# A change to a kernel

A Trainium2 kernel in raw Bass. Each change is traced through the code before it is run; then its result is given, and at the end why.

## The inputs

From the reference program:

~~~python
kernel_name = 'mk_adaln_ffn_d2_seqx_r4_a8d453'
~~~

The reference program's inputs, by name, type and shape:

~~~text
x: float32 [16, 256, 256]
cond_1024: float32 [16, 256]
L0_cond_router_W: float32 [512, 8]
L0_cond_router_bias: float32 [8]
L0_cond_w1: float32 [256, 512]
L0_cond_w3: float32 [256, 512]
L0_cond_w2: float32 [512, 256]
L0_cond_W1e: float32 [8, 256, 256]
L0_cond_W2e: float32 [8, 256, 256]
L0_ffn_gamma: float32 [256]
L0_ffn_beta: float32 [256]
L0_ffn_w_q: float32 [2048, 256]
L0_ffn_keys: float32 [8, 64, 2, 128]
L0_ffn_key_in: float32 [4096, 256]
L0_ffn_key_out: float32 [4096, 256]
L1_cond_Wx: float32 [256, 1024]
L1_cond_Wh: float32 [256, 1024]
L1_cond_b: float32 [1024]
L1_ffn_ln1_g: float32 [256]
L1_ffn_ln1_b: float32 [256]
L1_ffn_w_qkv: float32 [256, 768]
L1_ffn_b_qkv: float32 [768]
L1_ffn_w_o: float32 [256, 256]
L1_ffn_b_o: float32 [256]
L1_ffn_ln2_g: float32 [256]
L1_ffn_ln2_b: float32 [256]
L1_ffn_gate_w: float32 [256, 8]
L1_ffn_gate_b: float32 [8]
L1_ffn_W1: float32 [8, 256, 1024]
L1_ffn_b1: float32 [8, 1024]
L1_ffn_W2: float32 [8, 1024, 256]
L1_ffn_b2: float32 [8, 256]
~~~

## The kernel

This version passes the check below. Parts that the changes do not touch are left out, as marked.

~~~python
import concourse.bass as bass
from concourse import mybir
from contextlib import ExitStack
NB, T, D = 16, 256, 256
N = NB * T
class Arena:
    def __init__(self, t, words):
        self.t, self.words, self.at = t, words, 0
    def take(self, *dims, dt=None):
        n = 1
        for d in dims:
            n *= d
        half = dt is not None and mybir.dt.size(dt) == 2
        w = (n + 1) // 2 if half else n
        w = (w + 7) // 8 * 8
        v = self.t[:, self.at:self.at + w]
        self.at += w
        assert self.at <= self.words, (self.at, self.words)
        if dt is not None:
            v = v.bitcast(dt)
        v = v[:, 0:n]
        if len(dims) == 2:
            v = v.rearrange("p (a b) -> p a b", a=dims[0])
        elif len(dims) == 3:
            v = v.rearrange("p (a b c) -> p a b c", a=dims[0], b=dims[1])
        elif len(dims) == 4:
            v = v.rearrange("p (a b c d) -> p a b c d", a=dims[0], b=dims[1], c=dims[2])
        return v
# ... lines 29 to 34 left out
def build(nc, I, out):
    f32, f16, bf16, u32 = mybir.dt.float32, mybir.dt.float16, mybir.dt.bfloat16, mybir.dt.uint32
    ALU, ACT, AX = mybir.AluOpType, mybir.ActivationFunctionType, mybir.AxisListType
    WORDS = 53200
    ctx = ExitStack()
    with ctx:
        s = Sems(nc, ctx)
        arena = Arena(ctx.enter_context(nc.sbuf_tensor("arena", [128, WORDS], f32)), WORDS)
        ps = ctx.enter_context(nc.psum_tensor("ps", [128, 4096], f32))
# ... lines 44 to 48 left out
        take = arena.take
        def take_at(at, *dims, dt=None):
            keep, arena.at = arena.at, at
            v = take(*dims, dt=dt)
            arena.at = keep
            return v
        def bank(b, n=1):
            return ps[:, 512 * b:512 * (b + n)]
        def flat(v):
            return v.rearrange("p a b -> p (a b)")
        def stage_end(e, k):
            e.drain().then_inc(s["stage"], 1)
            e.wait_ge(s["stage"], 5 * k)
        ident, iota8, epst = take(128), take(8), take(1)
# ... lines 63 to 65 left out
        route_at = arena.at
        slot, g12, eid = take(2, 32, dt=u32), take(2, 32), take(72, dt=u32)
        tok, dst, sel = take(72, dt=u32), take(72, dt=u32), take(2, 72)
        base = arena.at
        io8_32 = iota8.unsqueeze(1).to_broadcast([128, 32, 8])
        def assign_vector(e, d, k, o1, o2, oo, cum, tot, pre_, cnt8, cntu, nb8, end8, cmp_, sf, eidf):
# ... lines 72 to 86 left out
            e.tensor_scalar(cntu, cntu, 7, None, ALU.logical_shift_right).then_inc(d, 1)
# ... lines 88 to 125 left out
        def invert_start_vector(e, d, k, v0, bu, bf):
# ... lines 127 to 130 left out
            e.tensor_scalar(bu[:, 1], sl_, 7, None, ALU.logical_shift_right).then_inc(iv, 1)
# ... lines 132 to 175 left out
        after_a = arena.at
        xT, axs_, sh = take(2, N), take(32, 256), take(32, 256)
        w1, w3, w2 = take(2, 512), take(2, 512), take(4, 256)
        we_at = arena.at
# ... lines 180 to 186 left out
        a_oh = take_at(after_a + 8192, 4, 128, 16, dt=f16)
        a_bk = take_at(after_a + 16384 + 14 * 256, 4 * 2 * 72 * 16, dt=f16).rearrange("p (g v n c) -> p g v n c", g=4, v=2, n=72)
        arena.at = base
# ... lines 190 to 192 left out
        i8 = take(32, 8, dt=u32)
        r_one = [take(32, 8) for _ in range(3)]
        r_tab = [take(32, 8), take(32, 8), take(32, 8), take(8), take(8, dt=u32), take(8), take(8), take(72, 8),
                 take(2, 32), take(72)]
        dn, fl, rr = take(32), take(32), take(32)
        a_bu, a_bf, a_w, a_pad = take(2, 64, dt=u32), take(2, 64, dt=f16), take(3, 72), take(72)
        assert arena.at <= after_a
        ya = [take_at(after_a + 8192 + 512 * i, 2, 256) for i in range(16)]
        ya += [take_at(we_at + 512 * i, 2, 256) for i in range(16)]
        ya4 = [take_at(after_a + 8192 + 2048 * i, 8, 256) for i in range(4)] + [take_at(we_at + 2048 * i, 8, 256) for i in range(4)]
        arena.at = WORDS - 256
# ... lines 204 to 230 left out
        def shared_scalar(e, n):
# ... lines 232 to 237 left out
            for j in range(2):
# ... lines 239 to 241 left out
                e.activation(sh[:, 4 * n + 2 * j:4 * n + 2 * j + 2, :], bank(4 + j).rearrange("p (a b) -> p a b", a=2),
                             ACT.Copy).then_inc(s["sh_cp"], 1)
# ... lines 244 to 251 left out
        def expert_head_tensor(e, n):
# ... lines 253 to 255 left out
            e.transpose(bank(n % 2)[:, 0:128], axs[n % NXA][:, 0:128], ident)
            e.transpose(bank(n % 2)[:, 128:256], axs[n % NXA][:, 128:256], ident).then_inc(s["a_tr"], 1)
# ... lines 258 to 277 left out
        def expert_head_scalar(e, n):
# ... lines 279 to 282 left out
            e.activation(ahb[i], bank(i)[:, 0:256].rearrange("p (a b) -> p a b", a=2), ACT.Copy).then_inc(s["a_hb"], 1)
# ... lines 284 to 329 left out
        def combine_tensor(e, n):
            e.wait_ge(s["cb"], 8 * n + 8)
            for c in range(2):
                if n:
                    e.wait_ge(s["cx"], 2 * n - 1 + c)
                for j in range(4):
                    m = e.transpose(bank(6 + c)[:, 128 * j:128 * j + 128], sh[:, 4 * n + j, 128 * c:128 * c + 128], ident)
                m.then_inc(s["c_tr"], 1)
        def combine_scalar(e, n):
            for c in range(2):
                e.wait_ge(s["c_tr"], 2 * n + c + 1)
                e.activation(xcT[:, c, 512 * n:512 * n + 512], bank(6 + c), ACT.Copy, scale=1.0 / 3.0
# ... lines 342 to 397 left out
        def moe1_vector(e):
            rd = s["rd"]
            e.memset(epst, 1e-5).then_inc(s["ones"], 1)
# ... lines 401 to 435 left out
            e.reciprocal(rr, rr).then_inc(rd, 1)
# ... lines 437 to 478 left out
            for c in range(2):
                e.bn_aggr(mv0[:, c, :], flat(st[:, c])).then_inc(s["bn"], 1)
# ... lines 481 to 489 left out
        def moe1_sync(e):
            e.dma_start(ident, I["ident"]).then_inc(s["rw"], 16)
# ... lines 492 to 523 left out
        wq, kT, Wh = take_at(after_a, 16, 256), take_at(after_a + 4096, 16, 64), take_at(WORDS - 2304, 2, 1024)
        kin, kout = take_at(after_a + 8192, 32 * 2 * 128).rearrange("p (k j d) -> p k j d", k=2, j=32), \
            take_at(after_a + 16384, 32, 256)
        arena.at = WORDS - 7744
# ... lines 528 to 542 left out
        def prep_scalar(e):
            e.wait_ge(s["ones"], 1)
            e.wait_ge(s["ab"], 1)
            e.activation(a_, mv[:, :, 1], ACT.Sqrt, bias=epst).then_inc(s["a_sq"], 1)
        def prep_vector(e):
# ... lines 548 to 550 left out
            e.reciprocal(a_, a_).then_inc(ab, 1)
# ... lines 552 to 574 left out
        arena.at = after_a
        G = [take(32, 128), take(32, 128)]
        assert arena.at == after_a + 8192
        arena.at = after_a + 24576
# ... lines 579 to 582 left out
        S8, I8, T16 = take(16, 8), take(16, 8, dt=u32), take(2, 8, 8, dt=f16)
        sc, pk = take(8, 8), take(8, 8, dt=u32)
        ab, abf = take(2, 64, dt=u32), take(2, 64, dt=f16)
# ... lines 586 to 593 left out
        gtc, mm2 = take_at(route_at, 320), take_at(route_at + 320, 128)
        assert route_at + 448 <= base
        assert arena.at <= WORDS - 7744, arena.at - WORDS + 7744
        NBLK = 32
# ... lines 598 to 610 left out
        def gdense_scalar(e, blk, jp):
            e.wait_ge(s["gd"], 16 * blk + jp + 1)
            if blk >= 2:
                e.wait_ge(s["om"], 16 * (blk - 2) + jp + 1)
            e.activation(G[blk % 2][:, 2 * jp:2 * jp + 2, :], bank(2 + jp % 2)[:, 0:256].rearrange("p (a b) -> p a b", a=2),
                         ACT.Gelu).then_inc(s["G"], 1)
        def sim_norm_scalar(e, blk):
            if blk:
                e.wait_ge(s["sim"], 2 * blk)
            for c in range(2):
                a = e.activation(xn[:, c, :], xcT[:, c, 128 * blk:128 * blk + 128], ACT.Identity, bias=b_[:, c:c + 1],
                                 scale=a_[:, c:c + 1])
# ... lines 623 to 666 left out
        def split_vector(e, blk):
            tk, k = s["tk"], 20 * blk
            e.wait_ge(tk, k + 7)
            e.tensor_scalar(ab[:, 0], pk.rearrange("p a b -> p (a b)"), 3, None, ALU.logical_shift_right)
# ... lines 671 to 680 left out
        def rows_vector(e, blk):
# ... lines 682 to 697 left out
            e.reciprocal(ss, ss).then_inc(tk, 1)
# ... lines 699 to 704 left out
        def topk_scalar(e, blk):
            e.wait_ge(s["tk"], 20 * blk + 8)
            e.activation(es, es, ACT.Exp).then_inc(s["es"], 1)
        def ztrans_tensor(e, blk):
# ... lines 709 to 711 left out
            for i in range(3):
                m = e.transpose(bank(1)[:, 128 * i:128 * i + 128], Z[:, i].rearrange("p a b -> p (a b)"), ident)
            m.then_inc(s["z_tr"], 1)
        def ztrans_scalar(e, blk):
# ... lines 716 to 719 left out
            e.activation(R16[0:64, 0:3], tp[0:64, :, 0:64], ACT.Copy)
            e.activation(R16[64:128, 0:3], tp[64:128, :, 64:128], ACT.Copy).then_inc(s["zr"], 1)
# ... lines 722 to 759 left out
        def outmm_tensor(e, blk, jp):
# ... lines 761 to 766 left out
            m.then_inc(s["om"], 1)
        def x1_vector(e, blk):
            bb = blk % 2
            e.wait_ge(s["om"], 16 * blk + 16)
# ... lines 771 to 775 left out
        def x1_sync(e, blk):
# ... lines 777 to 779 left out
            if blk + 2 < NBLK:
                e.dma_start(xr[:, bb, :], I["xtb"][blk + 2]).then_inc(s[f"xr{bb}"], 16)
        def x1_tensor(e, blk):
            e.wait_ge(s["x1"], blk + 1)
            if blk + 3 < NBLK:
                e.wait_ge(s["tk"], 20 * (blk + 3) + 3)
            e.transpose(bank(1)[:, 0:128], x1[:, blk % 2, 0:128], ident)
            e.transpose(bank(1)[:, 128:256], x1[:, blk % 2, 128:256], ident).then_inc(s["x1tr"], 1)
        def x1_scalar(e, blk):
            e.wait_ge(s["x1tr"], blk + 1)
            e.activation(xcT[:, :, 128 * blk:128 * blk + 128], bank(1)[:, 0:256].rearrange("p (a b) -> p a b", a=2),
                         ACT.Copy).then_inc(s["x1T"], 1)
# ... lines 792 to 811 left out
        def step_tensor(e, t):
            e.wait_ge(s["seed"], t + 1)
            if t:
                e.wait_ge(s["lv"], 4 * t)
# ... lines 816 to 821 left out
        def seed_scalar(e, t):
# ... lines 823 to 825 left out
            e.activation(gate_ps, xWl[:, t % 8], ACT.Copy).then_inc(s["seed"], 1)
        def gates_scalar(e, t):
            e.wait_ge(s["st"], t + 1)
            e.activation(gtc[:, 0:256], gate_ps, ACT.Tanh, scale=0.5).then_inc(s["gt"], 1)
        def cell_scalar(e, t):
            e.wait_ge(s["lv"], 4 * t + 2)
            e.activation(th, gtc[:, 256:320], ACT.Tanh, scale=0.5).then_inc(s["th"], 1)
        def cell_vector(e, t):
            lv = s["lv"]
            e.wait_ge(s["gt"], t + 1)
            e.scalar_tensor_tensor(mm2, gtc[:, 0:128], 1.0, gtc[:, 192:320], ALU.add, ALU.mult).then_inc(lv, 1)
            e.wait_ge(lv, 4 * t + 1)
            e.scalar_tensor_tensor(gtc[:, 256:320], mm2[:, 64:128], 0.5, mm2[:, 0:64], ALU.mult, ALU.add).then_inc(lv, 1)
        def hidden_vector(e, t):
            lv = s["lv"]
            e.wait_ge(s["th"], t + 1)
            e.scalar_tensor_tensor(hs_, gtc[:, 128:192], 1.0, th, ALU.add, ALU.mult).then_inc(lv, 1)
            e.wait_ge(lv, 4 * t + 3)
            e.transpose(xcT[:, :, 16 * t:16 * t + 32], hs_).then_inc(lv, 1)
# ... lines 845 to 847 left out
        def seed_of(i, k):
            t = 8 * i - 15 + k
            return range(t, t + 1) if 0 <= t < 8 * NBLK else ()
        def peer_tensor(e):
# ... lines 852 to 854 left out
            e.matmul(gate_ps, ident, Kc[:, 0, 0:256], start=True, stop=True).then_inc(s["g_on"], 1)
            for i in range(-3, NBLK):
                past, mid, more = i >= 1, 0 <= i + 1 < NBLK, 0 <= i + 2 < NBLK
                for jp in range(16):
# ... lines 859 to 868 left out
                        wgroup_tensor(e, i + 1, jp // 4)
                    if past and jp == 6:
                        x1_tensor(e, i - 1)
                    if past and jp == 7:
                        xw_tensor(e, i - 1, 0)
                    if past and jp == 10:
                        xw_tensor(e, i - 1, 1)
                    if more and jp == 14:
                        ztrans_tensor(e, i + 2)
                    if jp == 15 and i + 3 < NBLK:
                        sim_tensor(e, i + 3, 0)
            x1_tensor(e, NBLK - 1)
            xw_tensor(e, NBLK - 1, 0)
            xw_tensor(e, NBLK - 1, 1)
# ... lines 883 to 888 stand in the diff
            for i in range(-3, NBLK):
                past, mid, more = i >= 1, 0 <= i + 1 < NBLK, 0 <= i + 2 < NBLK
                for k in range(8):
                    for t in step_of(i, k):
                        gates_scalar(e, t)
                    for t in seed_of(i, k):
                        seed_scalar(e, t)
                    for t in step_of(i, k):
                        cell_scalar(e, t)
                    if more:
                        gdense_scalar(e, i + 2, 2 * k)
                    if past and k == 3:
                        x1_scalar(e, i - 1)
                    if more and k == 7:
                        ztrans_scalar(e, i + 2)
                    if more:
                        gdense_scalar(e, i + 2, 2 * k + 1)
                    if more and k == 5:
                        topk_scalar(e, i + 2)
                    if k == 6 and i + 3 < NBLK:
                        sim_norm_scalar(e, i + 3)
            x1_scalar(e, NBLK - 1)
            for k in range(16):
                for t in step_of(NBLK, k):
                    gates_scalar(e, t)
                for t in seed_of(NBLK, k):
# ... lines 915 to 920 stand in the diff
                for k in range(8):
                    for t in step_of(i, k):
                        cell_vector(e, t)
                    if more:
                        if k in (1, 2):
                            place_vector(e, b, 4 * k - 4, 4 * k - 2)
                        elif k == 3:
                            pairs_vector(e, b)
                        elif k == 4:
                            best2_vector(e, b, 0, 4)
                        elif k == 5:
                            split_vector(e, b)
                        elif k == 6:
                            match_vector(e, b)
# ... lines 935 to 944 left out
                    if more:
# ... lines 946 to 948 left out
                        elif k == 1:
                            place_vector(e, b, 2, 4)
                        elif k == 2:
                            place_vector(e, b, 6, 16)
                        elif k == 4:
                            best2_vector(e, b, 4, 8)
                            place2_vector(e, b)
                        elif k == 6:
                            rows_vector(e, b)
                        elif k == 7:
                            ztrans_vector(e, b)
                            onehot_vector(e, b, 0)
            xw_vector(e, NBLK - 1)
            for k in range(16):
# ... lines 963 to 968 stand in the diff
            for blk in range(NBLK):
                x1_sync(e, blk)
                xw_sync(e, blk)
        arena.at = after_a
        hall = take(32, 258)
        hx = hall[:, :, 0:256]
        lnp = take(4, 2)
        qkv_at = arena.at
        wqkv, wo = take(2, 768), take(2, 256)
        bqk, hm = take(4), take(3, 2)
        bv, bo = take(256), take(256)
        gw, gb_ = take(2, 8), take(8)
        mm8, ii8 = take(32, 8), take(32, 8, dt=u32)
# ... lines 982 to 988 stand in the diff
        h1T = take(2, 256)
        KA = [[take(2, 256) for _ in range(2)] for _ in range(3)]
        QA = [[take(2, 256) for _ in range(2)] for _ in range(3)]
        VA = take(3, 2, 16, 32)
        mx = [take(2, 2, 8) for _ in range(2)]
        nmT = [take(512) for _ in range(2)]
        PT = [take(4, 512) for _ in range(2)]
        OT = [take(4, 256) for _ in range(2)]
        rs = take(32)
        on, oT = take(2, 256), take(2, 256)
        h2 = take(2, 256)
        NXB = 4
        xb = [take(256) for _ in range(NXB)]
        dd = take(32)
        assert arena.at <= WORDS - 10240
        ROW = (16, 0)
        SLOTS = 86
        EARLY = {11 + 4 * i: (1, 3 + i) for i in range(5)}
        EARLY.update({31 + 4 * i: (0, i) for i in range(4)})
        EARLY.update({47: (0, 4), 55: (0, 5), 71: (0, 6)})
        def at(t, o):
# ... lines 1010 to 1043 stand in the diff
                m = 2 * q + j
                x = e.tensor_scalar(xh[:, j], hx[:, m], mv1[:, m, 0:1], rstd[:, m:m + 1], ALU.subtract, ALU.mult)
            x.then_inc(s["p_xh"], 1)
            e.wait_ge(s["p_xh"], q + 1)
            for m in (2 * q, 2 * q + 1):
                x = e.tensor_tensor(hx[:, m], hx[:, m], bo, ALU.add)
            x.then_inc(s["p_hb"], 1)
        def h1_tensor(e, q, b):
            e.wait_ge(s["p_xh"], q + 1)
            for c in range(2):
                for j in range(2):
                    m = e.transpose(bank(b)[:, 256 * c + 128 * j:256 * c + 128 * j + 128], xh[:, j, 128 * c:128 * c + 128], ident)
            m.then_inc(s["p_tr"], 1)
        def h1_scalar(e, q, b):
# ... lines 1058 to 1060 left out
            for c in range(2):
                a = e.activation(h1T[:, c], bank(b)[:, 256 * c:256 * c + 256], ACT.Identity, bias=lnp[:, 1, c:c + 1],
                                 scale=lnp[:, 0, c:c + 1])
            a.then_inc(s["p_h1"], 1)
        def proj_tensor(e, c, b, done):
            for k in range(2):
                m = e.matmul(bank(b)[:, 0:256], wqkv[:, k, 128 * c:128 * c + 128], h1T[:, k], start=(k == 0), stop=(k == 1))
            m.then_inc(s[done], 1)
        def k0_scalar(e, q):
# ... lines 1070 to 1072 left out
            for v in range(2):
                a = e.activation(KA[q % 3][v][:, 0], bank(0)[:, 0:256], ACT.Identity, bias=kbs[:, v, 0:1], scale=hm[:, 0, v:v + 1])
# ... lines 1075 to 1082 left out
        def q0_scalar(e, q):
# ... lines 1084 to 1086 left out
            for v in range(2):
                a = e.activation(QA[q % 3][v][:, 0], bank(0)[:, 0:256], ACT.Identity, bias=qbs[:, v, 0:1], scale=hm[:, 2, v:v + 1])
            a.then_inc(s["p_ea"], 1)
        def q1_vector(e, q):
            e.wait_ge(s["p_mm"], 4 * q + 4)
            if q >= 3:
                e.wait_ge(s["s2"], 4 * q - 8)
            for v in range(2):
                x = e.tensor_scalar(QA[q % 3][v][:, 1], bank(1)[:, 0:256], hm[:, 2, v:v + 1], qbs[:, v, 1:2], ALU.mult, ALU.add)
            x.then_inc(s["p_ev"], 1)
        def v_tensor(e, j, b):
            for k in range(2):
                m = e.matmul(bank(b)[:, 0:256], h1T[:, k, 128 * j:128 * j + 128], wqkv[:, k, 512:768], start=(k == 0),
                             stop=(k == 1))
# ... lines 1101 to 1106 stand in the diff
                            bv.rearrange("p (h d) -> p h d", h=16), ALU.add).then_inc(s["p_vv"], 1)
        def rows_tensor(e, i):
            q, g = i // 4, i % 4
            v, c = g // 2, g % 2
            if g == 0:
                e.wait_ge(s["p_ea"], 2 * q + 2)
                e.wait_ge(s["p_ev"], 2 * q + 2)
            for qb in range(2):
                for j in range(4):
                    m = e.matmul(bank(j)[:, 256 * qb:256 * qb + 256], QA[q % 3][v][32 * j:32 * j + 32, c, 128 * qb:128 * qb + 128],
                                 KA[q % 3][v][32 * j:32 * j + 32, c, :], start=True, stop=True)
            m.then_inc(s["s1"], 1)
        def maxima_vector(e, i, j, n):
            q, g = i // 4, i % 4
# ... lines 1121 to 1128 left out
        def max_tensor(e, q):
            e.wait_ge(s["r1"], 12 * q + 12)
            for c in range(2):
                for qb in range(2):
                    m = e.transpose(bank(5)[0:8, 256 * c + 128 * qb:256 * c + 128 * qb + 128], mx[q % 2][:, qb, c], ident)
            m.then_inc(s["tm"], 1)
        def max_scalar(e, q):
# ... lines 1136 to 1138 left out
            e.activation(nmT[q % 2][0:8], bank(5)[0:8], ACT.Copy).then_inc(s["nmv"], 1)
# ... lines 1140 to 1155 left out
        def exp_scalar(e, i):
# ... lines 1157 to 1160 left out
            e.activation(p[:, 0], bank(4), ACT.Exp).then_inc(s["ex"], 1)
            e.activation(p[:, 1], bank(5), ACT.Exp).then_inc(s["ex"], 1)
            e.activation(p[:, 2:4], bank(6, 2).rearrange("p (j n) -> p j n", j=2), ACT.Exp).then_inc(s["ex"], 1)
        def values_tensor(e, i):
# ... lines 1165 to 1169 left out
            for kc in range(2):
                for j in range(4):
                    m = e.matmul(bank(4)[32 * j:32 * j + 32, 0:256], VA[:, q % 3, kc, 8 * c + 2 * j + v],
                                 PT[i % 2][:, j, 256 * kc:256 * kc + 256], start=(kc == 0), stop=(kc == 1))
            m.then_inc(s["vm"], 1)
        def values_scalar(e, i):
# ... lines 1176 to 1179 left out
            e.activation(OT[q % 2][:, g], bank(4)[:, 0:256], ACT.Copy).then_inc(s["ot"], 1)
        def back_tensor(e, q):
            e.wait_ge(s["ot"], 4 * q + 4)
            for qb in range(2):
                for g in range(4):
                    m = e.transpose(bank(5 + qb)[:, 128 * g:128 * g + 128], OT[q % 2][:, g, 128 * qb:128 * qb + 128], ident)
            m.then_inc(s["tb"], 1)
        def back_vector(e, q):
            e.wait_ge(s["tb"], q + 1)
            ob = bank(5, 2).rearrange("p (n d) -> p n d", d=32)
            e.reciprocal(rs, ob[:, :, 16]).then_inc(s["po_rs"], 1)
# ... lines 1191 to 1199 left out
        def oT_tensor(e, q):
            e.wait_ge(s["po_on"], q + 1)
            for c in range(2):
                for j in range(2):
                    m = e.transpose(bank(6)[:, 256 * c + 128 * j:256 * c + 128 * j + 128], on[:, j, 128 * c:128 * c + 128], ident)
# ... lines 1205 to 1213 left out
                for k in range(2):
                    m = e.matmul(bank(0)[:, 256 * j:256 * j + 256], oT[:, k, 128 * j:128 * j + 128], wo[:, k],
                                 start=(k == 0), stop=(k == 1))
            m.then_inc(s["po_wo"], 1)
        def res_vector(e, q):
            e.wait_ge(s["po_wo"], q + 1)
            e.wait_ge(s["p_hb"], q + 1)
            for j in range(2):
                m = 2 * q + j
                e.tensor_tensor(hx[:, m], bank(0)[:, 256 * j:256 * j + 256], hx[:, m], ALU.add).then_inc(s["po_h"], 1)
        def norm2_vector(e, q):
            for m in (2 * q, 2 * q + 1):
                e.wait_ge(s["po_h"], m + 1)
                e.bn_stats(stt6[:, m], hx[:, m]).then_inc(s["po_bs"], 1)
# ... lines 1228 to 1245 stand in the diff
            x.then_inc(s["po_xn"], 1)
        def h2_tensor(e, q):
            e.wait_ge(s["po_xn"], q + 1)
            for c in range(2):
                for j in range(2):
                    m = e.transpose(bank(0)[:, 256 * c + 128 * j:256 * c + 128 * j + 128],
                                    hx[:, 2 * q + j, 128 * c:128 * c + 128], ident)
            m.then_inc(s["po_t2"], 1)
        def h2_scalar(e, q):
            e.wait_ge(s["po_t2"], q + 1)
            if q:
                e.wait_ge(s["po_gm"], q)
            for c in range(2):
                a = e.activation(h2[:, c], bank(0)[:, 256 * c:256 * c + 256], ACT.Identity, bias=lnp[:, 3, c:c + 1],
                                 scale=lnp[:, 2, c:c + 1])
# ... lines 1261 to 1283 left out
        def weight_scalar(e, q):
            e.wait_ge(s["po_dd"], 4 * q + 1)
            d_ = dd[:, 2 * q:2 * q + 2]
            e.activation(d_, d_, ACT.Exp).then_inc(s["po_de"], 1)
        def weight_vector(e, q):
# ... lines 1289 to 1292 left out
            e.reciprocal(g1, g1).then_inc(s["po_dd"], 1)
# ... lines 1294 to 1300 left out
        def early_sync(e, v, x, rows):
            if v == 0:
                e.wait_ge(s["n1_cp"], 32)
                if x >= 4:
                    e.wait_ge(s["nrow"], rows)
            w, name, done = ((Wr1, "W1", "ew1"), (Wr2, "W2", "ew2"))[v]
            e.dma_start(w[:, x], I[name][:, x].rearrange("p a b -> p (a b)")).then_inc(s[done], 16)
# ... lines 1308 to 1335 left out
        def free_high_tensor(e, t):
            i, iv = batch(t - 1, 9), batch(t - 1, 10)
            if i is not None:
                e.wait_ge(s["ex"], 3 * i + 3)
            if iv is not None:
                e.wait_ge(s["ot"], iv + 1)
            for q in at(t - 1, 0):
                e.wait_ge(s["p_h1"], q + 1)
            for q in at(t - 1, 20):
                e.wait_ge(s["po_lg"], q + 1)
            for q in at(t - 1, 14):
                e.wait_ge(s["po_on"], q + 1)
            for q in at(t - 1, 7):
                e.wait_ge(s["nmv"], q + 1)
# ... lines 1350 to 1370 stand in the diff
                free_high_tensor(e, t)
                if i2 is not None:
                    cols_tensor(e, i2)
                free_low_tensor(e, t)
                if i1 is not None:
                    rows_tensor(e, i1)
                if iv is not None:
                    if i2 is not None:
                        e.wait_ge(s["ex"], 3 * i2 + 1)
                    values_tensor(e, iv)
                for q in at(t, 0):
                    if i2 is not None:
                        e.wait_ge(s["ex"], 3 * i2 + 2)
                    h1_tensor(e, q, 5)
# ... lines 1385 to 1416 left out
                        e.wait_ge(s["ex"], 3 * i2 + 2)
                    max_tensor(e, q)
                for q in at(t, 15):
                    if i2 is not None:
                        e.wait_ge(s["ex"], 3 * i2 + 3)
                    oT_tensor(e, q)
                for q in at(t, 19):
                    if i1 is not None:
                        e.wait_ge(s["r1"], 3 * i1 + 1)
                    h2_tensor(e, q)
                for q in at(t, 3):
                    if i1 is not None:
                        e.wait_ge(s["r1"], 3 * i1 + 2)
                    v_tensor(e, 1, 1)
# ... lines 1431 to 1436 stand in the diff
                i2, iv = batch(t, 9), batch(t, 10)
                if i2 is not None:
                    exp_scalar(e, i2)
                if iv is not None:
                    values_scalar(e, iv)
                for q in at(t, 0):
# ... lines 1443 to 1450 stand in the diff
                    max_scalar(e, q)
                for q in at(t, 24):
                    weight_scalar(e, q)
                for q in at(t, 19):
# ... lines 1455 to 1462 stand in the diff
                e.tensor_scalar(qbs[:, v], bqk[:, 0:2], hm[:, 2, v:v + 1], None, ALU.mult).then_inc(s["a_cst"], 1)
# ... lines 1464 to 1469 stand in the diff
                    norm2_vector(e, q)
                if i1 is not None:
                    maxima_vector(e, i1, 0, 1)
                    maxima_vector(e, i1, 1, 1)
                for q in at(t, 14):
                    back_vector(e, q)
                if i1 is not None:
                    maxima_vector(e, i1, 2, 2)
                for q in at(t, 20):
                    gate_vector(e, q)
                for q in at(t, 16):
                    res_vector(e, q)
                for q in at(t, 1):
                    k1_vector(e, q)
                    v_vector(e, q, 0, 2)
                for q in at(t, 2):
                    q1_vector(e, q)
                for q in at(t, 15):
                    oT_vector(e, q)
                for q in at(t, 3):
                    v_vector(e, q, 1, 1)
                for q in at(t, 24):
                    weight_vector(e, q)
                for q in at(t, 23):
# ... lines 1494 to 1505 stand in the diff
                    if q:
                        xh_gpsimd(e, q)
        def attn_sync(e):
            for i in range(2):
                e.wait_ge(s[f"x1s{i}"], 16 * NBLK // 2)
            for t in range(SLOTS):
                for q in at(t, 7):
                    max_sync(e, q)
                if t in EARLY:
                    early_sync(e, *EARLY[t], 32 + 32 * len([u for u in range(t) for q in at(u, 25)]))
                for q in at(t, 25):
                    rows_store_sync(e, q)
                for q in at(t, 13):
                    xb_load_sync(e, q)
                for q in at(t, 18):
                    xb_store_sync(e, q)
            for i in range(NXB):
# ... lines 1523 to 1528 stand in the diff
            e.dma_start(gb_, I["gate_b"]).then_inc(s["atw"], 16)
            e.dma_start(xnd[N:N + 128], I["zrow"]).then_inc(s["nrow"], 16)
            e.dma_start(x2d[N:N + 128], I["zrow"][:, 0:256]).then_inc(s["nrow"], 16)
        arena.at = m2_at
        ii8f = take(32, 8)
        q_one = [take(32, 8), take(32, 8), take(32, 8)]
        q_tab = [take(32, 8), take(32, 8), take(32, 8), take(8), take(8, dt=u32), take(8), take(8), take(72, 8),
                 take(2, 32), take(72)]
        q_bu, q_bf, q_w = take(2, 64, dt=u32), take(2, 64, dt=f16), take(3, 72)
        q_oh, q_bk = take(4, 128, 16, dt=f16), take(4 * 2 * 72 * 16, dt=f16).rearrange("p (g v n c) -> p g v n c", g=4, v=2, n=72)
        assert arena.at <= WORDS - 16384
        NX = 4
        arena.at = qkv_at
# ... lines 1542 to 1545 left out
        assert arena.at <= qkv_at + 2048
        arena.at = m2_at
# ... lines 1548 to 1552 left out
        assert arena.at <= WORDS - 16384
        def xs_count(n):
            return 16 * uses(NBK, n % NX, 8) + 16 * (n // NX + 1)
        def route_tensor(e):
            assign_tensor(e, s["qd"], 3, q_one[2])
            for g in range(4):
                invert_tensor(e, 24, g, 5, q_oh, q_bk)
        def route_scalar(e):
            e.dma_start(b1, I["b1"]).then_inc(s["eb"], 16)
        def route_vector(e):
            d = s["qd"]
            e.wait_ge(s["po_tp"], 32)
            e.tensor_copy(ii8f, ii8).then_inc(d, 1)
            e.wait_ge(d, 1)
            e.tensor_tensor(q_one[0], ii8f[:, :, 0:1].to_broadcast([128, 32, 8]), io8_32, ALU.is_equal).then_inc(d, 1)
            e.tensor_tensor(q_one[1], ii8f[:, :, 1:2].to_broadcast([128, 32, 8]), io8_32, ALU.is_equal).then_inc(d, 1)
            assign_vector(e, d, 3, *q_one, *q_tab)
            invert_start_vector(e, d, 3, 24, q_bu, q_bf)
            for g in range(4):
                invert_vector(e, 24, g, q_bf, q_oh, q_bk)
            invert_end_vector(e, 24, 5, q_w)
            e.wait_ge(s["iv"], 44)
            e.tensor_copy(tok, q_w[:, 0]).then_inc(s["iv"], 1)
        def route_sync(e):
            e.dma_start(Wr1[:, 7], I["W1"][:, 7].rearrange("p a b -> p (a b)")).then_inc(s["ew1"], 16)
            for x in range(3):
                e.dma_start(Wr2[:, x], I["W2"][:, x].rearrange("p a b -> p (a b)")).then_inc(s["ew2"], 16)
        reg = {}
        def head_tensor(e, n):
# ... lines 1582 to 1585 left out
            e.transpose(bank(i)[:, 0:128], xs[n % NX][:, 0:128], ident)
            e.transpose(bank(i)[:, 128:256], xs[n % NX][:, 128:256], ident).then_inc(s["a_tr"], 1)
# ... lines 1588 to 1621 left out
        def head_scalar(e, n):
# ... lines 1623 to 1626 left out
            for c in range(2):
                a = e.activation(hb[i][:, c], bank(i)[:, 128 * c:128 * c + 128], ACT.Identity, bias=lnp[:, 3, c:c + 1],
                                 scale=lnp[:, 2, c:c + 1])
            a.then_inc(s["a_hb"], 1)
        def w2_scalar(e, n):
# ... lines 1632 to 1634 left out
            e.activation(Wb2[n % 2].rearrange("p a b -> p (a b)").unsqueeze(1), Wr2[:, bass.ds(r, 1)], ACT.Copy
                         ).then_inc(s["a_w2"], 1)
        def up_scalar(e, n):
# ... lines 1638 to 1642 left out
            for g in range(4):
                a = e.activation(hid[i][:, 4 + g], bank(3 + 2 * i)[:, 128 * g:128 * g + 128], ACT.Relu,
                                 bias=bb1[i][:, 4 + g:5 + g])
# ... lines 1646 to 1723 left out
                if n + NX < NBK:
                    xs_load_gpsimd(e, n + NX)
        def moe2_sync(e):
            e.dma_start(b2r, I["b2"]).then_inc(s["eb"], 16)
            e.wait_ge(s["acc"], 16 * NBK)
            to = out.rearrange("b t d -> (b t d)").rearrange("(g p n) -> g p n", g=4, p=128)
            fr = x2d[0:N].rearrange("t d -> (t d)").rearrange("(g p n) -> g p n", g=4, p=128)
            for g in range(4):
                e.dma_start(to[g], fr[g]).then_inc(s["out"], 16)
            e.wait_ge(s["out"], 64)
        def tensor(e):
            moe1_tensor(e)
            stage_end(e, 1)
            prep_tensor(e)
# ... lines 1738 to 1750 stand in the diff
            stage_end(e, 1)
            prep_vector(e)
            stage_end(e, 2)
            e.memset(gtc, 0.0)
# ... lines 1755 to 1767 stand in the diff
            stage_end(e, 1)
            prep_scalar(e)
# ... lines 1770 to 1792 stand in the diff
            stage_end(e, 1)
            prep_sync(e)
            stage_end(e, 2)
# ... lines 1796 to 1808 stand in the diff
        block.vector(vector)
        block.scalar(scalar)
        block.gpsimd(gpsimd)
        block.sync(sync)
def layout(i):
    import numpy as np
    def kp(a, k):
        return np.ascontiguousarray(a.reshape(k, 128, *a.shape[1:]).swapaxes(0, 1))
    def rep(a):
        return np.ascontiguousarray(np.broadcast_to(a.reshape(1, -1), (128, a.size)))
    def by_unit(a):
        return np.ascontiguousarray(a.reshape(a.shape[0], 4, 4, 64).swapaxes(1, 2)).reshape(a.shape[0], 1024)
    own = (np.arange(128)[:, None] // 16 % 2 == np.arange(2)[None, :]).astype(np.float32)
    aux = (np.arange(128)[:, None] % 32 == np.array([[16, 0]])).astype(np.float32)
# ... lines 1823 to 1826 left out
    d = {
# ... lines 1828 to 1856 left out
        "ident": np.eye(128, dtype=np.float32),
# ... lines 1858 to 1883 left out
~~~

## The check

Each version is built for the chip and then run in the instruction-level simulator with its race detector on. The run must end, and the outputs must be finite and agree with the reference within bounds. A version can fail by a data race, a semaphore race, a deadlock, NaN or inf, wrong values, a read of memory that it has not written, or a refusal by the build. The simulator fills memory that was never written with NaN and refuses most reads of bytes that still belong to an earlier tile.

## Change 1, to the kernel above

~~~diff
--- before.py
+++ after.py
@@ -883,6 +883,7 @@
             for k in range(16):
                 for t in step_of(NBLK, k):
                     step_tensor(e, t)
+                norm1_tensor(e, 2 * k, 2 + k % 4)
         def peer_scalar(e):
             e.wait_ge(s["ab"], 5)
             e.wait_ge(s["g_on"], 1)
@@ -915,6 +916,7 @@
                     seed_scalar(e, t)
                 for t in step_of(NBLK, k):
                     cell_scalar(e, t)
+                norm1_scalar(e, 2 * k, 2 + k % 4)
         def peer_vector(e):
             for i in range(-3, NBLK):
                 past, mid, more, b = i >= 1, 0 <= i + 1 < NBLK, 0 <= i + 2 < NBLK, i + 2
@@ -963,6 +965,7 @@
                 for t in step_of(NBLK, k):
                     cell_vector(e, t)
                     hidden_vector(e, t)
+                norm1_vector(e, 2 * k)
         def peer_sync(e):
             for blk in range(2):
                 e.dma_start(xr[:, blk, :], I["xtb"][blk]).then_inc(s[f"xr{blk}"], 16)
@@ -982,7 +985,9 @@
         m2_at = arena.at
         Wr1, Wr2 = take_at(after_a - 8192, 8, 2048), take_at(WORDS - 16384, 8, 2048)
         lgt = take(32, 8)
-        stt6, mv1, rstd = take(32, 6), take(32, 2), take(32)
+        stt6, mv1, rs_at = take(32, 6), take(32, 2), arena.at
+        rstd, var, half_u, yy = take(32), take(32), take(32, dt=u32), take(32)
+        rs_u, var_u = take_at(rs_at, 32, dt=u32), take_at(rs_at + 32, 32, dt=u32)
         hT = xcT[:, :, 0:N].rearrange("p c (t b) -> p c t b", b=16)
         qbs, kbs = take(2, 2), take(2, 2)
         xh = take(2, 256)
@@ -1010,34 +1015,52 @@
             return ((t - o) // 4,) if (t - o) % 4 == 0 and 0 <= (t - o) // 4 < 16 else ()
         def batch(t, o):
             return t - o if 0 <= t - o < 64 else None
+        def place(m):
+            return m // 2 + 16 * (m % 2)
         def norm1_tensor(e, m, b):
-            if m >= 10:
-                e.wait_ge(s["n1_cp"], m - 5)
+            if m % 2 == 0 and m >= 8:
+                e.wait_ge(s["n1_cp"], place(m) - 3)
             for c in range(2):
-                at_ = 256 * (m % 2) + 128 * c
-                x = e.transpose(bank(b)[:, at_:at_ + 128], hT[:, c, 128 * (m % 2):128 * (m % 2) + 128, m // 2], ident)
+                x = e.transpose(bank(b)[:, 128 * c:128 * c + 128], hT[:, c, 128 * (m % 2):128 * (m % 2) + 128, m // 2], ident)
             x.then_inc(s["n1_tr"], 1)
         def norm1_scalar(e, m, b):
-            e.wait_ge(s["n1_tr"], (m | 1) + 1 if m >= 4 else m + 1)
+            e.wait_ge(s["n1_tr"], place(m) + 1)
             e.activation(hx[:, m].rearrange("p (g v u) -> p v g u", g=4, v=2),
-                         bank(b)[:, 256 * (m % 2):256 * (m % 2) + 256].rearrange("p (v g u) -> p v g u", v=2, g=4), ACT.Copy,
-                         scale=0.5
+                         bank(b)[:, 0:256].rearrange("p (v g u) -> p v g u", v=2, g=4), ACT.Copy, scale=0.5
                          ).then_inc(s["n1_cp"], 1)
         def norm1_vector(e, m):
-            e.wait_ge(s["n1_cp"], m + 1)
+            i = place(m)
+            e.wait_ge(s["n1_cp"], i + 1)
             e.bn_stats(stt6[:, m], hx[:, m]).then_inc(s["n1_bs"], 1)
-            e.wait_ge(s["n1_bs"], m + 1)
-            e.bn_aggr(mv1[:, m], stt6[:, m]).then_inc(s["n1_ba"], 1)
-        def norm1_end_scalar(e, m0, m1_):
-            e.wait_ge(s["n1_ba"], m1_)
-            e.activation(rstd[:, m0:m1_], mv1[:, m0:m1_, 1], ACT.Sqrt, bias=epst).then_inc(s["n1_sq"], 1)
-        def norm1_end_vector(e, m0, m1_):
-            e.wait_ge(s["n1_sq"], 1 if m0 == 0 else 2)
-            e.reciprocal(rstd[:, m0:m1_], rstd[:, m0:m1_]).then_inc(s["n1_rc"], 1)
+            e.wait_ge(s["n1_bs"], 2 * i + 1)
+            e.bn_aggr(mv1[:, m], stt6[:, m]).then_inc(s["n1_bs"], 1)
+        def guess_vector(e, c, done, n):
+            e.tensor_scalar(var[:, c], mv1[:, c, 1], 1e-5, None, ALU.add).then_inc(s[done], 1)
+            e.wait_ge(s[done], n + 1)
+            e.tensor_scalar(half_u[:, c], var_u[:, c], 1, None, ALU.logical_shift_right).then_inc(s[done], 1)
+            e.wait_ge(s[done], n + 2)
+            e.tensor_scalar(rs_u[:, c], half_u[:, c], -1.0, 1597463007.0, ALU.mult, ALU.add).then_inc(s[done], 1)
+        def newton_gpsimd(e, c, done, n):
+            for i in range(3):
+                e.tensor_tensor(yy[:, c], rstd[:, c], rstd[:, c], ALU.mult).then_inc(s[done], 1)
+                e.wait_ge(s[done], n + 4 * i + 1)
+                e.tensor_tensor(yy[:, c], yy[:, c], var[:, c], ALU.mult).then_inc(s[done], 1)
+                e.wait_ge(s[done], n + 4 * i + 2)
+                e.tensor_scalar(yy[:, c], yy[:, c], -0.5, 1.5, ALU.mult, ALU.add).then_inc(s[done], 1)
+                e.wait_ge(s[done], n + 4 * i + 3)
+                e.tensor_tensor(rstd[:, c], rstd[:, c], yy[:, c], ALU.mult).then_inc(s[done], 1)
+                e.wait_ge(s[done], n + 4 * i + 4)
+        def norm1_guess_vector(e, k, c):
+            e.wait_ge(s["n1_bs"], (32, 36, 64)[k])
+            guess_vector(e, c, "n1_gu", 3 * k)
+        def norm1_gpsimd(e, k, c):
+            e.wait_ge(s["n1_gu"], 3 * k + 3)
+            newton_gpsimd(e, c, "n1_rc", 12 * k)
+        EVEN, FIRST, REST = slice(0, 32, 2), slice(1, 5, 2), slice(5, 32, 2)
         def norm1_of(t):
-            return [(4 + 6 * t + i, (4, 6, 7)[i // 2]) for i in range(6) if 4 + 6 * t + i < 32] if 0 <= t < 5 else []
+            return [(5 + 6 * t + 2 * i, (4, 6, 7)[i]) for i in range(3) if 5 + 6 * t + 2 * i < 32] if 0 <= t < 5 else []
         def xh_gpsimd(e, q):
-            e.wait_ge(s["n1_rc"], 1 if q < 2 else 2)
+            e.wait_ge(s["n1_rc"], 24 if q < 2 else 36)
             if q:
                 e.wait_ge(s["p_tr"], q)
             for j in range(2):
@@ -1101,6 +1124,8 @@
             m.then_inc(s["p_vm"], 1)
         def v_vector(e, q, j, b):
             e.wait_ge(s["p_vm"], 2 * q + j + 1)
+            if q < 3:
+                e.wait_ge(s["va"], 1)
             if q >= 3:
                 e.wait_ge(s["vm"], 4 * q - 8)
             e.tensor_tensor(VA[:, q % 3, j, :, 0:16], bank(b)[:, 0:256].rearrange("p (h d) -> p h d", h=16),
@@ -1228,18 +1253,15 @@
             for m in (2 * q, 2 * q + 1):
                 e.wait_ge(s["po_bs"], m + 2 * q + 1)
                 e.bn_aggr(mv1[:, m], stt6[:, m]).then_inc(s["po_bs"], 1)
-        def norm2_scalar(e, q):
             e.wait_ge(s["po_bs"], 4 * q + 4)
-            r = rstd[:, 2 * q:2 * q + 2]
-            e.activation(r, mv1[:, 2 * q:2 * q + 2, 1], ACT.Ln, bias=epst).then_inc(s["po_ln"], 1)
-            e.wait_ge(s["po_ln"], q + 1)
-            e.activation(r, r, ACT.Exp, scale=-0.5).then_inc(s["po_sq"], 1)
+            guess_vector(e, slice(2 * q, 2 * q + 2), "po_gu", 3 * q)
         def norm2_gpsimd(e, q):
             for m in (2 * q, 2 * q + 1):
                 e.wait_ge(s["po_h"], m + 1)
                 e.wait_ge(s[f"x_in{m % NXB}"], 16 * (m // NXB + 2))
                 e.tensor_tensor(xb[m % NXB], xb[m % NXB], hx[:, m], ALU.add).then_inc(s["po_x2"], 1)
-            e.wait_ge(s["po_sq"], q + 1)
+            e.wait_ge(s["po_gu"], 3 * q + 3)
+            newton_gpsimd(e, slice(2 * q, 2 * q + 2), "po_rc", 12 * q)
             e.wait_ge(s["po_x2"], 2 * q + 2)
             for m in (2 * q, 2 * q + 1):
                 x = e.tensor_scalar(hx[:, m], hx[:, m], mv1[:, m, 0:1], rstd[:, m:m + 1], ALU.subtract, ALU.mult)
@@ -1350,21 +1372,13 @@
             for q in at(t - 1, 15):
                 e.wait_ge(s["po_oT"], q + 1)
             for m, b in norm1_of(t - 1):
-                e.wait_ge(s["n1_cp"], m + 1)
-        def norm_tensor(e):
-            for m in range(4):
-                norm1_tensor(e, m, m)
-        def norm_scalar(e):
-            for m in range(4):
-                norm1_scalar(e, m, m)
-            norm1_end_scalar(e, 0, 4)
-        def norm_vector(e):
-            for m in range(4):
-                norm1_vector(e, m)
-            norm1_end_vector(e, 0, 4)
+                e.wait_ge(s["n1_cp"], place(m) + 1)
         def norm_gpsimd(e):
-            e.memset(VA, 1.0)
+            e.wait_ge(s["om"], 16 * NBLK)
+            e.memset(VA, 1.0).then_inc(s["va"], 1)
         def attn_tensor(e):
+            for m in (1, 3):
+                norm1_tensor(e, m, 3 + m // 2)
             e.wait_ge(s["atw"], 144)
             for t in range(SLOTS):
                 i1, i2, iv = batch(t, 3), batch(t, 9), batch(t, 10)
@@ -1431,6 +1445,8 @@
                 for m, b in norm1_of(t):
                     norm1_tensor(e, m, b)
         def attn_scalar(e):
+            for m in (1, 3):
+                norm1_scalar(e, m, 3 + m // 2)
             e.wait_ge(s["atw"], 144)
             e.wait_ge(s["a_cst"], 4)
             for t in range(SLOTS):
@@ -1443,8 +1459,6 @@
                     h1_scalar(e, q, 5)
                 for q in at(t, 1):
                     k0_scalar(e, q)
-                for q in at(t, 17):
-                    norm2_scalar(e, q)
                 for q in at(t, 2):
                     q0_scalar(e, q)
                 for q in at(t, 7):
@@ -1455,8 +1469,6 @@
                     h2_scalar(e, q)
                 for m, b in norm1_of(t):
                     norm1_scalar(e, m, b)
-                if t == 5:
-                    norm1_end_scalar(e, 4, 32)
         def attn_vector(e):
             e.wait_ge(s["atw"], 144)
             for v in range(2):
@@ -1464,6 +1476,10 @@
                 e.tensor_scalar(kbs[:, v], bqk[:, 2:4], hm[:, 0, v:v + 1], hm[:, 1, v:v + 1], ALU.mult, ALU.add
                                 ).then_inc(s["a_cst"], 1)
             e.wait_ge(s["a_cst"], 4)
+            norm1_guess_vector(e, 0, EVEN)
+            for m in (1, 3):
+                norm1_vector(e, m)
+            norm1_guess_vector(e, 1, FIRST)
             for t in range(SLOTS):
                 i1 = batch(t, 3)
                 for q in at(t, 17):
@@ -1494,12 +1510,16 @@
                     top_vector(e, q)
                 for m, b in norm1_of(t):
                     norm1_vector(e, m)
-                if t == 5:
-                    norm1_end_vector(e, 4, 32)
+                if t == 4:
+                    norm1_guess_vector(e, 2, REST)
         def attn_gpsimd(e):
+            norm1_gpsimd(e, 0, EVEN)
+            norm1_gpsimd(e, 1, FIRST)
             e.wait_ge(s["atw"], 144)
             xh_gpsimd(e, 0)
             for t in range(SLOTS):
+                if t == 5:
+                    norm1_gpsimd(e, 2, REST)
                 for q in at(t, 17):
                     norm2_gpsimd(e, q)
                 for q in at(t, -2):
@@ -1523,6 +1543,7 @@
                 e.wait_ge(s[f"yg{i}"], xo_count(28 + i))
             e.wait_ge(s["nrow"], 32 + 32 * 16)
         def attn_load_sync(e):
+            e.wait_ge(s["om"], 16 * NBLK)
             for tile, name in ((lnp, "ln"), (wqkv, "wqkv"), (wo, "wo"), (bqk, "bqk"), (hm, "half"), (bv, "bv"), (bo, "bo")):
                 e.dma_start(tile, I[name]).then_inc(s["atw"], 16)
             e.dma_start(gw, I["gate_w"]).then_inc(s["atw"], 16)
@@ -1738,13 +1759,10 @@
             stage_end(e, 2)
             stage_end(e, 3)
             peer_tensor(e)
+            attn_tensor(e)
             stage_end(e, 4)
-            norm_tensor(e)
+            route_tensor(e)
             stage_end(e, 5)
-            attn_tensor(e)
-            stage_end(e, 6)
-            route_tensor(e)
-            stage_end(e, 7)
             moe2_tensor(e)
         def vector(e):
             moe1_vector(e)
@@ -1755,13 +1773,10 @@
             e.memset(xWl, 0.0)
             stage_end(e, 3)
             peer_vector(e)
+            attn_vector(e)
             stage_end(e, 4)
-            norm_vector(e)
+            route_vector(e)
             stage_end(e, 5)
-            attn_vector(e)
-            stage_end(e, 6)
-            route_vector(e)
-            stage_end(e, 7)
             moe2_vector(e)
         def scalar(e):
             moe1_scalar(e)
@@ -1770,23 +1785,19 @@
             stage_end(e, 2)
             stage_end(e, 3)
             peer_scalar(e)
+            attn_scalar(e)
             stage_end(e, 4)
-            norm_scalar(e)
+            route_scalar(e)
             stage_end(e, 5)
-            attn_scalar(e)
-            stage_end(e, 6)
-            route_scalar(e)
-            stage_end(e, 7)
             moe2_scalar(e)
         def gpsimd(e):
             moe1_gpsimd(e)
-            for k in range(1, 5):
+            for k in range(1, 4):
                 stage_end(e, k)
             norm_gpsimd(e)
+            attn_gpsimd(e)
+            stage_end(e, 4)
             stage_end(e, 5)
-            attn_gpsimd(e)
-            stage_end(e, 6)
-            stage_end(e, 7)
             moe2_gpsimd(e)
         def sync(e):
             moe1_sync(e)
@@ -1796,13 +1807,11 @@
             e.dma_start(io8k, I["iota8k"]).then_inc(s["iot"], 16)
             stage_end(e, 3)
             peer_sync(e)
+            attn_load_sync(e)
+            attn_sync(e)
             stage_end(e, 4)
-            attn_load_sync(e)
+            route_sync(e)
             stage_end(e, 5)
-            attn_sync(e)
-            stage_end(e, 6)
-            route_sync(e)
-            stage_end(e, 7)
             moe2_sync(e)
         block = ctx.enter_context(nc.Block())
         block.tensor(tensor)
~~~

### Trace

1. The diff, in order.
- Tails of `peer_tensor`, `peer_scalar`, `peer_vector`: even tile `2 * k` joins each step `k` (PSUM banks 2 to 5, `n1_tr`, `n1_cp`, `n1_bs`).
- Buffers: `var`, `half_u`, `yy` added after `rstd`; `rs_u` and `var_u` are u32 views.
- `norm1_*`: counts use `place(m)`; each tile takes columns 0:256 of its bank; square root and reciprocal become a bit guess on Vector (`n1_gu`) and Newton steps on GpSimd (`n1_rc`).
- `v_vector`: waits `va` for q < 3.
- `norm2_*`: the same guess and Newton (`po_gu`, `po_rc`); the ScalarE part is gone.
- `free_high_tensor`: `place(m) + 1`. The `norm_*` functions go, except the `VA` memset behind `om`.
- `attn_tensor`, `attn_scalar`, `attn_vector`, `attn_gpsimd`: odd tiles 1 and 3 first (banks 3 and 4), then slots; `attn_load_sync` waits `om`.
- Main: the barriers between peer, norm and attention go; five stages remain.

2. Stage numbers. Tensor, vector, scalar and sync each run stages 1 to 5. GpSimd runs `range(1, 4)`, then 4 and 5. Each `stage_end(e, k)` waits 5 * k with five engines, so the counts agree.

3. Tile numbering. `place` gives evens 0..15 and odds 16..31. `norm1_of(0)` = 5, 7, 9; `norm1_of(4)` = 29, 31. Issue order is evens, 1, 3, 5, ..., 31, so `n1_tr` and `n1_cp` run in place order. `n1_bs` rises by 2 per tile: 32 after the evens, 36 after 1 and 3, 64 at the end, which matches `(32, 36, 64)[k]`. `early_sync` still wants 32 copies, the final total.

4. Newton counts. Each pass makes 12 increments, so bases 0, 12, 24 end at 12, 24, 36. `xh_gpsimd` waits 24 for q < 2 (tiles 0 to 3) and 36 afterwards. GpSimd reaches pass 2 at t = 5 and needs `n1_gu` 9, produced at the end of Vector's t = 4; q = 2 is first needed at t = 6. No cycle appears there.

5. Guess operands. `rstd` takes exactly 32 words, so `rs_at + 32` is `var`. `var` is written before `var_u` is read, with `done` waits between. The fp32 multiply and add round the integer to about 7 digits, harmless for a seed followed by three Newton steps. The GpSimd operands are all in SBUF. `norm2`: two stats and two aggregates per q give `4 * q + 4`, and `po_gu` 3 per q fits.

6. Early writes over peer memory. `hall` starts at `after_a` and covers both `G` halves plus 64 words of `kin`. Scalar writes tiles after `n1_tr`, which comes after every `outmm_tensor` on the PE. The Trainium skill's TensorE page states that MATMULs start and complete in program order, so readers of `G` are finished. `stt6`, `mv1` and the loaded weights lie between `after_a + 8256` and `after_a + 16384`, in `kin`; `VA` lies at about `after_a + 19200`, in `kout`. The loads and the memset wait `om` at 512. Whether anything else reads those two regions is in omitted lines; nothing printed does.

7. The space total cannot be formed, because lines before `after_a` are omitted; growth is 96 words.

8. Even tiles, middle of the tail. `seed_of(32, k)` gives t = 241 + k, and the scalar order gates, seed, cell places step t = 240 + k. At k = 0 the tensor waits `lv` 960, so steps up to 239 are stored. Even tiles read t = 0..127 only. Bank reuse: k = 4 (m = 8) waits `n1_cp` 1, the copy of k = 0, also bank 2; k = 15 (m = 30) waits 12, the copy of k = 11, bank 5. The even tiles are ordered.

9. Odd tile 1, the first new access after the tail. It reads `hT[:, c, 128:256, 0]`, which includes t = 255. Who orders that read after its writer? The writer is `hidden_vector(e, 255)`: `e.transpose(xcT[:, :, 16 * t:16 * t + 32], hs_).then_inc(lv, 1)`, columns 4080 onward, taking `lv` to 1024. The last `lv` wait on the tensor queue is in `step_tensor`: `e.wait_ge(s["lv"], 4 * t)` = 1020 at t = 255, so only step 254 is covered. Afterwards come the matmuls of step 255, then `norm1_tensor(30)` with `n1_cp` 12, a count of old even copies.

10. Could another printed line close it? `attn_tensor` begins with `for m in (1, 3): norm1_tensor(e, m, 3 + m // 2)`, and `atw` is waited only afterwards. `norm1_tensor` waits only under `if m % 2 == 0 and m >= 8`, so an odd m waits for nothing. The removed `stage_end(e, 4)` between `peer_tensor` and the norms used to supply this order. The omitted lines of `step_tensor` cannot wait, ahead of its matmuls, for the hidden write of step 255, since that write depends on step 255's own matmul result through `st`, `gt` and `th`.

11. On the machine: after step 255's matmul, Scalar still has a tanh, Vector two operations, Scalar another tanh and Vector two more before the columns of t = 255 are stored. The PE meanwhile needs only tile 30's transposes before it reads them for tile 1, and tile 3 follows. The write and the read of `xcT` are unordered, and the read would normally run first and take old contents.

12. The banks of odd tiles. Tile 1 takes bank 3, last used at k = 13. Seed 256 is issued by Scalar at k = 14 after the k = 13 copy, and ScalarE is strict FIFO, so step 255's seed wait covers that copy. Tile 3 takes bank 4, last used at k = 14 (m = 28). Its copy needs `n1_cp` 15. At k = 14 that copy follows both seed 255 and cell 254, so neither `seed` 256 nor `lv` 1020 covers it, and `n1_cp` 12 does not either. A PE write and a ScalarE read of one bank are therefore unordered as well; the Trainium skill's PSUM page says the hardware does not arbitrate such a pair. This one is possible rather than timing-certain.

13. The remaining places. `v_vector` waits `va` for q < 3, and the later readers of `VA` come through `p_vv`. `early_sync` with v = 1 has no wait of its own, but slot 11 follows `max_sync` of slot 7, whose data needs tile 1 and so sits far past the peer tail.

14. Weighing: the counts, the buffers and the even tiles hold. The unordered access on `xcT` for t = 255 is present on every schedule, with the bank 4 reuse beside it. Wrong values would follow from the stale columns, but the unordered pair itself is what the detector should meet first. The forecast is a data race.

Verdict before the run: it fails with a data race (chance of passing: 4 in 100).

### Result

The version failed with a data race.

~~~text
PsumBankConflict: PSUM bank conflict (core 0): PE WRITE(ps) and the earlier Activation READ(ps) both use PSUM bank 4, partitions 0-31, and nothing orders them: the earlier instruction is Activation instruction #1693 and engine PE is only synchronized with Activation instructions through #1692.
Prior Instruction I-41676 : ACT Activation wait:S[n1_tr]>=15 out=[dt.float32@arena_set+17472:[[53200, 128], [32, 2], [64, 4], [1, 32]]] in=[dt.float32@ps_set+2048:[[4096, 128], [1, 256]], 0, 0.5, 0] func=ActivationFunctionType.Copy  update:S[n1_cp]++1
Current Instruction I-17267 :  PE Matmult out=[dt.float32@ps_set+2048:[[4096, 128], [1, 128]]] in=[dt.float32@arena_set:[[53200, 128], [1, 128]], dt.float32@arena_set+4073:[[53200, 128], [16, 128]]] start_tensor_calc=True stop_tensor_calc=True is_transpose=True tile_size=(128, 128) tile_position=(0, 0) 
~~~

## Trying a fix

Step 12 found this: PE's bank 4 write reads offset 4073, odd tile 3; Activation #1693 waits `n1_tr` 15, the copy of `m` = 28, whose `n1_cp` is 15. Step 9's `xcT` gap has the same origin. Ahead of the odd tiles, PE needs `lv` 1024 and `n1_cp` 16.

~~~diff
--- before.py
+++ after.py
@@ -1378,4 +1378,6 @@
             e.memset(VA, 1.0).then_inc(s["va"], 1)
         def attn_tensor(e):
+            e.wait_ge(s["lv"], 32 * NBLK)
+            e.wait_ge(s["n1_cp"], 16)
             for m in (1, 3):
                 norm1_tensor(e, m, 3 + m // 2)
~~~

`lv` reaches 1024 after `hidden_vector(e, 255)`, and `n1_cp` 16 covers every even copy, so both accesses become ordered. Neither producer needs an odd tile, so no cycle arises. Tile 5 reuses bank 4 after `h1_tensor`, whose `p_xh` wait leads back to the copy of tile 3. No space changes. The main risk is an overlap in left-out lines that the removed barriers also guarded, or the new arithmetic of the guess. Chance of passing: 77 in 100.

The patched version passed the check.

The run confirms that the bank 4 report is gone and that no second fault shows under the check; the patched version was not run on a chip. The patch cures both unordered pairs and keeps the change. By the queue orders `lv` 1024 alone covers both, since gates 255 follow the bank 4 copy, so `n1_cp` 16 looks redundant. No run tested either wait alone.

## Why change 1 failed

The rule is the Trainium skill's PSUM page: two engines that access one bank and quadrant at the same time are not arbitrated and raise `PSUM_COLLISION`. Before the change, `stage_end(e, 4)` between the peer tail and the norms supplied the order for `xcT`. The bank 4 copy of tile 28 is new in the peer tail: the change moved it there and gave tile 3's write no wait that covers it. An overlap on a chip would therefore harm the run (not run).

The trace in hindsight. Step 12 decided it, at "covers it, and `n1_cp` 12 does not either". Steps 9 to 11 found a second real hole by reading. No run reported it, and the patched version closes it with `lv` 1024.

Step 14 is false in "the unordered pair itself is what the detector should meet first", where the pair meant is the one on `xcT`: the message reports bank 4. Steps 6 and 7 rest in part on left-out lines, and the passing run of the patched version shows no fault there under the check.

To carry over. When a stage barrier between two phases is removed, list for each PSUM bank the last accesses of the old phase, work that the change moved into it included, and the wait that covers them before another engine's first access in the new phase. Do the same for the last producer of every buffer that the new phase reads and the last users of every buffer that it overwrites.
